# A change to a kernel

A Trainium2 kernel in raw Bass. Each change is traced through the code before it is run; then its result is given, and at the end why.

## The inputs

From the reference program:

~~~python
kernel_name = 'mk_decoder_postln_d1_seqx_r4_e0d5b6'
~~~

The reference program's inputs, by name, type and shape:

~~~text
x: float32 [2, 1024, 256]
ctx_1024: float32 [2, 77, 256]
mask_BxSxS2_ik1: int32 [2, 1024, 77]
L0_attn_Wq: float32 [256, 256]
L0_attn_Wk: float32 [256, 256]
L0_attn_Wv: float32 [256, 256]
L0_xattn_Wq: float32 [256, 256]
L0_xattn_bq: float32 [256]
L0_xattn_Wk: float32 [256, 256]
L0_xattn_bk: float32 [256]
L0_xattn_Wv: float32 [256, 256]
L0_xattn_bv: float32 [256]
L0_xattn_Wo: float32 [256, 256]
L0_xattn_bo: float32 [256]
L0_ffn_Wg: float32 [256, 8]
L0_ffn_bg: float32 [8]
L0_ffn_W1: float32 [8, 256, 512]
L0_ffn_b1: float32 [8, 512]
L0_ffn_W2: float32 [8, 512, 256]
L0_ffn_b2: float32 [8, 256]
L0_ffn_gamma: float32 [256]
L0_ffn_beta: float32 [256]
~~~

## The kernel

This version passes the check below. Parts that the changes do not touch are left out, as marked.

~~~python
from contextlib import ExitStack
import concourse.bass as bass
from concourse import mybir
ALU = mybir.AluOpType
ACT = mybir.ActivationFunctionType
AX_X = mybir.AxisListType.X
F32 = mybir.dt.float32
BF16 = mybir.dt.bfloat16
I32 = mybir.dt.int32
U32 = mybir.dt.uint32
P = 128
B, S, D = 2, 1024, 256
H, HD = 16, 16
SC = 77
NE, F = 8, 512
NT = B * S // P
C2 = D // P
TG = B * S // 512
# ... lines 19 to 34 left out
VROWS = [min(P, HALF * SC - c * P) for c in range(VC)]
# ... lines 36 to 44 left out
MAXROW = 96
KROWS = 98
# ... lines 47 to 53 left out
LATE = 6
LOADS = len(Q_BLOCKS) + len(K_BLOCKS)
# ... lines 56 to 68 stand in the diff
            return ctx.enter_context(nc.sbuf_tensor(name, shape, dt))
        def sem(name):
            return ctx.enter_context(nc.semaphore(name))
        bank = [ctx.enter_context(nc.psum_tensor(f"bank{i}", [P, 512], F32)) for i in range(4, 8)]
        quad = ctx.enter_context(nc.psum_tensor("quad", [P, 4, 512], F32))
        bank = [quad[:, i, :] for i in range(4)] + [b[:, :] for b in bank]
        scratch = {w: nc.dram_tensor(f"{w}_parts", (2 * B, 3, HD, 2 * GH * S), BF16, kind="Internal").ap()
# ... lines 76 to 102 stand in the diff
        ctxT = context.enter_context(nc.sbuf_tensor("ctxT", [P, C2, B * SC], F32))
        k2T = context.enter_context(nc.sbuf_tensor("k2T", [P, 2, B * SC], F32))
# ... lines 105 to 107 left out
        topi = sb("topi", [P, NT, 8], U32)
        topf = sb("topf", [P, NT, 8])
        pick = sb("pick", [P, 2, NT, NE])
        chosen = sb("chosen", [P, NT, NE], BF16)
# ... lines 112 to 125 stand in the diff
        kbd = sb("kbd", [P, B, 2, 8, SC])
        vbd = sb("vbd", [P, B, 2, VC, P])
        xbeta = [kbd[:, :, :, :, :].rearrange("p b h e s -> p (b h e s)"), vbd[:, :, :, :, :].rearrange("p b h c q -> p (b h c q)")]
        xbeta = [v[:, 0:HT * D].rearrange("p (n d) -> p n d", d=D) for v in xbeta]
# ... lines 130 to 140 left out
        def sb1(name, shape, dt=F32):
            return first.enter_context(nc.sbuf_tensor(name, shape, dt))
        xT = sb1("xT", [P, C2, B * S])
        v_all = sb1("v_all", [P, NGRP, KT, GH, VW])
        qstack1, kstack1 = sb1("qstack1", [P, 2, GH, 512], BF16), sb1("kstack1", [P, GH, S], BF16)
        parts = sb1("parts", [P, RING, 3, 512], BF16)
# ... lines 147 to 153 stand in the diff
        probs = sb1("probs", [P, PR, 512])
        outT = sb1("outT", [P, 512])
        rden = sb1("rden", [P, 16])
        first.close()
        early = ctx.enter_context(ExitStack())
        def sbe(name, shape, dt=F32):
            return early.enter_context(nc.sbuf_tensor(name, shape, dt))
# ... lines 161 to 168 left out
        second = ctx.enter_context(ExitStack())
        def sb2(name, shape, dt=F32):
            return second.enter_context(nc.sbuf_tensor(name, shape, dt))
# ... lines 172 to 177 left out
        pT = sb2("pT", [P, 2, VC, 512])
# ... lines 179 to 187 stand in the diff
        hl = sb("hl", [P, 2, FC, P], BF16)
        ysb = sb("ysb", [P, YB, D])
        b2 = sb("b2", [P, NE, D])
        yg = sb("yg", [P, HT, 2, D])
# ... lines 192 to 194 left out
        qk_ready, hi_done, rest_done, mid_done, parts_done, low_done = map(sem, ("qk_ready", "hi_done", "rest_done", "mid_done", "parts_done", "low_done"))
# ... lines 196 to 200 left out
        neg_hi, neg_parts, neg_turned, neg_rows = map(sem, ("neg_hi", "neg_parts", "neg_turned", "neg_rows"))
        neg_loaded = sem("neg_loaded")
        scores_ready, probs_ready, probs_used = map(sem, ("scores_ready", "probs_ready", "probs_used"))
        o_copied, o_turned, o_recip, o_normed = map(sem, ("o_copied", "o_turned", "o_recip", "o_normed"))
# ... lines 205 to 207 left out
        chain, root_wanted, root_done = map(sem, ("chain", "root_wanted", "root_done"))
        last_shifted, last_divided = sem("last_shifted"), sem("last_divided")
        x1_done, x1_turned, x1T_done, x1b_done = map(sem, ("x1_done", "x1_turned", "x1T_done", "x1b_done"))
        v2_placed, v2_zeroed = sem("v2_placed"), sem("v2_zeroed")
        q2_ready, q2_done = sem("q2_ready"), sem("q2_done")
        s2_ready, s2_taken, s2_max, s2_shifted, p2_exp = map(sem, ("s2_ready", "s2_taken", "s2_max", "s2_shifted", "p2_exp"))
        s2_summed, s2_recip, p2_done, p2_turned, pT_done = map(sem, ("s2_summed", "s2_recip", "p2_done", "p2_turned", "pT_done"))
        o2_ready, o2T_done = sem("o2_ready"), sem("o2T_done")
        y2_ready, y2_done = sem("y2_ready"), sem("y2_done")
        x2_done, x2_turned, x2T_done, xrow_done, xlow_done = map(sem, ("x2_done", "x2_turned", "x2T_done", "xrow_done", "xlow_done"))
        logits_ready, gap_done, gap_exp, stat_done, mom_done = map(sem, ("logits_ready", "gap_done", "gap_exp", "stat_done", "mom_done"))
# ... lines 219 to 221 left out
        w_fetched = [sem("w1_fetched"), sem("w2_fetched")]
# ... lines 223 to 238 stand in the diff
        X1_BANK, Q2_BANK = [0, 6, 6, 6], [2, 6, 6, 6]
# ... lines 240 to 252 stand in the diff
        def job_of(u):
            n = EARLY_JOBS - 1 + u
            return n if EARLY_JOBS <= n < QK_JOBS else None
        V_BANK = [6 + m % 2 for m in range(V_JOBS)]
        def unit_slot(k):
            return (k // 2) % 2
        def await_outputs(eng, h):
            for i in range(YB):
                eng.wait_ge(ys_stored[i], 16 * len(range(i, (h + 1) * HB, YB)))
        def load_outputs(eng, h, i):
            src = ys[h][4 * P * i:4 * P * (i + 1), :].rearrange("(n p j) d -> p n (j d)", n=2, j=2)
            eng.dma_start(yg[:, 2 * i:2 * i + 2, :, :].rearrange("p n j d -> p n (j d)"), src).then_inc(yg_loaded[i], 16)
        @block.sync
        def _(sp):
            sp.dma_start(w_in["wq"][:, :, :], t["wqT"].rearrange("(c p) n -> p c n", p=P)).then_inc(w_loaded[0], 16)
# ... lines 268 to 270 left out
            for g in range(2):
                load_input(g)
                if g == 0:
                    for i, n in enumerate(("wk", "wv")):
                        sp.dma_start(w_in[n][:, :, :], t[n + "T"].rearrange("(c p) n -> p c n", p=P)).then_inc(w_loaded[i + 1], 16)
# ... lines 276 to 347 left out
                sp.wait_ge(w_stored[k], NE * 16)
# ... lines 349 to 362 stand in the diff
                        sp.wait_ge(out_done, n + 1)
                    else:
# ... lines 365 to 382 stand in the diff
            sp.wait_ge(mixed, 2)
            for i in range(0, HT // 2, 2):
                load_outputs(sp, 1, i)
# ... lines 386 to 389 left out
        def _(pe):
            def project(n, c):
# ... lines 392 to 398 left out
                mm = pe.matmul(bank[QK_BANK[n]], w_in[("wq", "wk")[w]][:, c, half * P:half * P + P], xT[:, c, g * 512:g * 512 + 512],
                               start=(c == 0), stop=(c == C2 - 1))
                if c == C2 - 1:
                    mm.then_inc(qk_ready, 1)
            def project_v(m, steps):
# ... lines 404 to 414 left out
                for step in steps:
                    i, c = step // C2, step % C2
                    tok = g * 512 + (2 * pair + i) * P
                    mm = pe.matmul(bank[V_BANK[m]][:, i * D:(i + 1) * D], xT[:, c, tok:tok + P], w_in["wv"][:, c, :],
# ... lines 419 to 421 left out
            def project_k2(half):
# ... lines 423 to 425 left out
                for c in range(C2):
                    mm = pe.matmul(bank[6][:, half * B * SC:(half + 1) * B * SC], w_in["cwk"][:, c, half * P:half * P + P], ctxT[:, c, :],
# ... lines 428 to 430 left out
            def project_v2(b):
                for c in range(C2):
                    mm = pe.matmul(bank[7][0:SC, b * D:(b + 1) * D], ctxT[:, c, b * SC:(b + 1) * SC], w_in["cwv"][:, c, :],
# ... lines 434 to 436 left out
            def max_pair(u, k, p, halves=(0, 1)):
# ... lines 438 to 441 left out
                for e in halves:
                    mm = pe.matmul(bank[2 * (p % 2) + e], q, kstack[slot][0:MAXROW, j, e * 512:e * 512 + 512],
# ... lines 444 to 455 left out
            def scores(u, k, i):
                slot, half, kt, j = unit_slot(k), k % 2, i // 4, i % 4
                pe.wait_ge(probs_ready, u * STEPS + i + 1)
                mm = pe.matmul(bank[4 + i % 2], kstack[slot][0:KROWS, j, kt * P:kt * P + P],
# ... lines 460 to 508 left out
            def project_q2(g, half):
                if half == 0:
                    pe.wait_ge(x1T_done, g * 2 + 2)
                for c in range(C2):
                    mm = pe.matmul(bank[Q2_BANK[g] + half], w_in["cwq"][:, c, half * P:half * P + P], x1T[:, c, :], start=(c == 0), stop=(c == C2 - 1))
                mm.then_inc(q2_ready, 1)
            def scores2(n, half):
# ... lines 516 to 527 left out
                for e in (2 * half, 2 * half + 1):
                    mm = pe.matmul(bank[e][:, 0:4 * SC], q2T[:, half, i * P:i * P + P],
# ... lines 530 to 548 left out
            def values2(g, half, queries=slice(0, 4 * P)):
# ... lines 550 to 555 left out
                for c in range(VC):
                    mm = pe.matmul(bank[6 + half][:, queries], vbd[0:VROWS[c], g // 2, half, c, :], pT[0:VROWS[c], half, c, queries],
                                   start=(c == 0), stop=(c == VC - 1))
                if queries.stop == 4 * P:
                    mm.then_inc(o2_ready, 1)
            def project_o2(g):
                pe.wait_ge(o2T_done, g * 2 + 2)
                for i in range(4):
                    for c in range(C2):
                        mm = pe.matmul(bank[6 + i // 2][:, (i % 2) * D:(i % 2 + 1) * D], o2T[:, c, i * P:i * P + P], w_in["cwo"][:, c, :],
                                       start=(c == 0), stop=(c == C2 - 1))
                    mm.then_inc(y2_ready, 1)
            def turn_x2(g):
                pe.wait_ge(x2_done, g * 4 + 4)
                pe.wait_ge(q2_done, min(2 * g + 6, 2 * TG))
                if g == TG - 2:
                    pe.wait_ge(s2_taken, NT)
                for c in range(C2):
                    for i in range(4):
                        tr = pe.transpose(bank[X2_BANK[g] + c][:, i * P:i * P + P], xres[:, 4 * g + i, c * P:c * P + P], ident[:, :])
                    tr.then_inc(x2_turned, 1)
# ... lines 577 to 583 stand in the diff
                for i in range(4):
                    tr = pe.transpose(bank[3][:, i * P:i * P + P], xres[:, NT - 4 + i, c * P:c * P + P], ident[:, :])
                tr.then_inc(x2_turned, 1)
            def logits2(g):
                pe.wait_ge(x2T_done, 2 * g + 2)
                if g == TG - 2:
                    pe.wait_ge(s2_taken, NT)
                elif g:
                    pe.wait_ge(logits_taken, g)
                for i in range(4):
                    for c in range(C2):
                        mm = pe.matmul(LOGITS[g][:, i * NE:(i + 1) * NE], x2T[:, c, i * P:(i + 1) * P], wg[:, c, :],
                                       start=(c == 0), stop=(c == C2 - 1))
                mm.then_inc(logits_ready, 1)
            def rank(g):
                h = g // 2
                pe.wait_ge(chosen_done, g + 1)
# ... lines 601 to 604 left out
                for i in range(4):
                    n = 4 * (g % 2) + i
                    pe.matmul(RANKS[h][:, n, :], before16[:, :], chosen[:, 4 * g + i, :], start=(n == 0), stop=True, skip_group_check=True)
# ... lines 608 to 613 stand in the diff
            when0 = [pairs0[3 * m:3 * m + 3] for m in range(4)] + [pairs0[12 + 2 * m:14 + 2 * m] for m in range(4)]
# ... lines 615 to 684 left out
            for n in range(NT):
# ... lines 686 to 701 left out
                if i == 3 and g < TG - 1:
                    values2(g, 0)
                    if n == NT - 5:
                        pe.wait_ge(s2_taken, NT - 2)
# ... lines 706 to 710 left out
                    project_o2(g)
# ... lines 712 to 717 stand in the diff
                pe.wait_ge(xb_loaded[m % XB], 16 * (m // XB) + 16)
# ... lines 719 to 724 left out
                tr.then_inc(xb_turned, 1)
            def hidden(m):
                h, i = m // HB, m % HB
                pe.wait_ge(tab_done, h + 1)
                e = pe.value_load(tab[0:1, h, i:i + 1], min_val=0, max_val=NE - 1)
                if m == 0:
                    pe.wait_ge(w_loaded_all, 32)
                    pe.wait_ge(s2_taken, NT)
# ... lines 733 to 737 left out
                for fc in range(FC):
                    terms = [(half, part, c) for c in range(C2) for half, part in ((0, 0), (0, 1), (1, 0))]
                    for k, (half, part, c) in enumerate(terms):
                        mm = pe.matmul(bank[m % 3][:, fc * P:(fc + 1) * P], w1[:, bass.ds(e, 1), half, c, fc * P:(fc + 1) * P].rearrange("p o f -> p (o f)"),
# ... lines 742 to 744 left out
            def output(m, e):
# ... lines 746 to 751 left out
                for k, (a, half, fc) in enumerate(terms):
                    mm = pe.matmul(bank[Y_BANK[m % 2]][:, 0:D], a[:, m % 2, fc, :],
                                   w2[:, bass.ds(e, 1), half, fc, :].rearrange("p o d -> p (o d)"), start=(k == 0), stop=(k == len(terms) - 1))
                mm.then_inc(y_ready, 1)
# ... lines 756 to 761 left out
            for m in range(BLOCKS):
# ... lines 763 to 769 left out
                elif m == 2:
                    logits2(TG - 1)
# ... lines 772 to 777 stand in the diff
                dve.wait_ge(hi_done, n + 1)
# ... lines 779 to 805 left out
            def negate(u, k):
                m, hi, low = rowmax[:, k % 2, :], negparts[:, k % 2, 0:16], negparts[:, k % 2, 16:32]
# ... lines 808 to 829 left out
            def link(ins):
                dve.wait_ge(chain, mark(ins))
            roots = [0]
            MEAN, VAR, RSTD, T0, T1, ROOT = range(6)
            def start_moments(lo, hi):
                row = [lnv[:, i, lo:hi] for i in range(8)]
# ... lines 836 to 845 left out
            def root_moments(lo, hi):
                row = [lnv[:, i, lo:hi] for i in range(8)]
# ... lines 848 to 855 left out
            def add_attention(tiles):
                marks = {}
# ... lines 858 to 904 left out
            def residual2(g):
                dve.wait_ge(x1b_done, 4 * g + 4)
                for i in range(5):
                    n = 4 * g + i
                    if i < 4:
                        dve.wait_ge(y2_ready, (n | 1) + 1)
                        dve.tensor_tensor(xres[:, n, :], bank[6 + i // 2][:, (i % 2) * D:(i % 2 + 1) * D], xres[:, n, :], ALU.add).then_inc(y2_done, 1)
# ... lines 912 to 915 left out
            def norm_x2(g):
                for n in range(4 * g, 4 * g + 4):
                    dve.tensor_scalar(xres[:, n, :], xres[:, n, :], lnv[:, MEAN, n:n + 1], lnv[:, RSTD, n:n + 1],
                                      ALU.subtract, ALU.mult).then_inc(x2_done, 1)
            def top_two(g):
                tiles = slice(4 * g, 4 * g + 4)
                dve.wait_ge(logits_ready, g + 1)
                dve.tensor_tensor(logits[:, tiles, :], LOGITS[g].rearrange("p (n e) -> p n e", e=NE),
                                  bg[:, :].rearrange("p (o e) -> p o e", o=1).to_broadcast([P, 4, NE]), ALU.add).then_inc(logits_taken, 1)
# ... lines 925 to 930 left out
                link(mx)
                link(dve.tensor_copy(topf[:, tiles, :], topi[:, tiles, :]))
                for j in range(2):
                    pk = dve.tensor_tensor(pick[:, j, tiles, :], iota[:, 0:NE].rearrange("p (o e) -> p o e", o=1).to_broadcast([P, 4, NE]),
# ... lines 935 to 942 stand in the diff
                total = ranked[:, HT, :]
                dve.wait_ge(ranks_ready, 2 * h + 2)
                dve.tensor_copy(ranked[:, :, :], RANKS[h]).then_inc(ranks_taken, 1)
                dve.wait_ge(ranks_taken, h + 1)
                link(dve.tensor_tensor(fill[:, :, :], total.rearrange("p (e o) -> p e o", o=1).to_broadcast([P, NE, 8]),
                                       efull[:, :].rearrange("p (o j) -> p o j", o=1).to_broadcast([P, NE, 8]), ALU.is_gt))
                link(dve.tensor_reduce(count, fill[:, :, :], AX_X, ALU.add))
                link(dve.tensor_tensor(fill[:, :, :], upto[:, :, :], count.rearrange("p (o e) -> p o e", o=1).to_broadcast([P, NE, NE]), ALU.mult))
                link(dve.tensor_reduce(ends, fill[:, :, :], AX_X, ALU.add))
                link(dve.tensor_tensor(starts, ends, count, ALU.subtract))
                link(dve.scalar_tensor_tensor(spot[:, :, :], starts.rearrange("p (o e) -> p o e", o=1).to_broadcast([P, HT, NE]), float(P),
                                              ranked[:, 0:HT, :], ALU.mult, ALU.add))
# ... lines 955 to 967 stand in the diff
                link(dve.tensor_scalar(gw[:, tiles, 3], gw[:, tiles, 1], 1.0, None, ALU.add))
                link(dve.reciprocal(gw[:, tiles, 2], gw[:, tiles, 3]))
                link(dve.tensor_tensor(gw[:, tiles, 3], gw[:, tiles, 1], gw[:, tiles, 2], ALU.mult))
            def low_x2(g):
# ... lines 972 to 982 stand in the diff
                    dve.wait_ge(y_ready, m - 1)
# ... lines 984 to 986 left out
            def keep_y(m):
# ... lines 988 to 992 left out
                if m >= YB:
                    dve.wait_ge(ys_stored[m % YB], 16 * (m // YB))
                dve.tensor_tensor(ysb[:, m % YB, :], bank[Y_BANK[m % 2]][:, 0:D],
                                  b2[:, bass.ds(e, 1), :].rearrange("p o d -> p (o d)"), ALU.add).then_inc(y_done, 1)
            def mix(g):
                h = g // 2
                for n in range(4 * g, 4 * g + 4):
                    dve.wait_ge(yg_loaded[n % HT // 2], 16 * h + 16)
                    ins = dve.scalar_tensor_tensor(acc[:, n, :], yg[:, n % HT, 0, :], gw[:, n, 2:3], xres[:, n, :], ALU.mult, ALU.add)
                link(ins)
                for n in range(4 * g, 4 * g + 4):
                    ins = dve.scalar_tensor_tensor(acc[:, n, :], yg[:, n % HT, 1, :], gw[:, n, 3:4], acc[:, n, :], ALU.mult, ALU.add)
# ... lines 1005 to 1060 left out
            for n in range(NT):
# ... lines 1062 to 1065 left out
                if i == 1:
# ... lines 1067 to 1070 left out
                    if g == TG - 1:
                        last_divide(n + 1)
# ... lines 1073 to 1078 stand in the diff
                    bn = residual2(g - 1)
                    link(bn)
# ... lines 1081 to 1084 left out
                    place(0)
                if n + FAR < NT:
# ... lines 1087 to 1092 stand in the diff
                    bn = add_attention((KT + 6, KT + 7))
                    link(bn)
                    start_moments(KT, NT)
                elif n == 3:
# ... lines 1097 to 1106 left out
            def group_stats(k, g):
                dve.wait_ge(mixed if k == 0 else normed, g + 1)
                for n in range(4 * g, 4 * g + 4):
                    dve.bn_stats(stats[:, n, :], acc[:, n, :]).then_inc(stat_done, 1)
                dve.wait_ge(stat_done, 4 * ORDER.index((k, g)) + 4)
                start_moments(4 * g, 4 * g + 4)
            def first_norm(g):
                root_moments(4 * g, 4 * g + 4)
                dve.wait_ge(xb_done, g + 1)
                tiles = range(4 * g, 4 * g + 4)
                for n in tiles:
                    ins = dve.scalar_tensor_tensor(acc[:, n, :], acc[:, n, :], lnv[:, MEAN, n:n + 1], rows["gamma"][:, :], ALU.subtract, ALU.mult)
                link(ins)
                for n in tiles:
                    ins = dve.scalar_tensor_tensor(acc[:, n, :], acc[:, n, :], lnv[:, RSTD, n:n + 1], xbeta[n // HT][:, n % HT, :], ALU.mult, ALU.add)
                ins.then_inc(normed, 1)
            def last_moments(g):
                lo, hi = 4 * g, 4 * g + 4
                root_moments(lo, hi)
                dve.scalar_tensor_tensor(lnv[:, 6, lo:hi], lnv[:, MEAN, lo:hi], -1.0, lnv[:, RSTD, lo:hi], ALU.mult, ALU.mult).then_inc(mom_done, 1)
            def last_norm(g):
                root_moments(4 * g, 4 * g + 4)
                for n in range(4 * g, 4 * g + 4):
# ... lines 1130 to 1136 stand in the diff
                if m == 0:
# ... lines 1138 to 1140 left out
                elif m == 1:
                    low_x2(TG - 2)
                elif m == 2:
                    low_x2(TG - 1)
                elif m == 3:
# ... lines 1146 to 1151 stand in the diff
                    if m == MIX[g]:
# ... lines 1153 to 1171 left out
        def _(act):
            def high(n):
# ... lines 1174 to 1177 left out
            def keep_values(m):
# ... lines 1179 to 1184 left out
                                        bank[V_BANK[m]][:, i * D:(i + 1) * D].rearrange("p (g j d) -> p g j d", g=NG, d=HD), ACT.Copy)
# ... lines 1186 to 1192 stand in the diff
            soon += [(rows[n][:, :], t[n].rearrange("(o n) -> o n", o=1).to_broadcast([P, D])) for n in ("cbv", "cbo", "gamma", "beta")]
# ... lines 1194 to 1201 left out
            for m in range(4):
                high(4 + m)
                keep_values(m)
                if m == 1:
                    for i in range(RING):
                        act.wait_ge(parts_stored[i], 48)
                    for row, part, n in K_BLOCKS:
                        src = scratch["k"][0:1, part:part + n, :, :].rearrange("o r d (g s) -> g (o r d) s", g=2)[0]
                        act.dma_start(kstack[0][row:row + n * HD, :, :].rearrange("p j s -> p (j s)"), src).then_inc(stack_loaded[0], 16)
# ... lines 1211 to 1227 left out
            def keep_turned(n):
# ... lines 1229 to 1231 left out
                for j, chunks in enumerate(TURNS):
# ... lines 1233 to 1237 left out
                    rows_ = VROWS[c]
# ... lines 1239 to 1355 left out
            await_outputs(act, 1)
# ... lines 1357 to 1361 left out
        def _(pool):
# ... lines 1363 to 1365 left out
            pool.wait_ge(v_zeroed, 2)
# ... lines 1367 to 1374 stand in the diff
            pool.wait_ge(probs_ready, 2)
# ... lines 1376 to 1400 left out
            step(pool.tensor_scalar(cap[:, :, :], cap[:, :, :], NO_CAP, MASKED, ALU.add, ALU.add))
            pool.wait_ge(k2_done, 1)
            for b in range(B):
                for half in range(2):
                    step(pool.tensor_tensor(kbd[:, b, half, :, :],
# ... lines 1406 to 1415 stand in the diff
                raw, two, src, dst = WEIGHTS[k]
                pool.dma_start(raw[:, :].rearrange("p (c f) -> p c f", c=src.shape[2]), src[e]).then_inc(w_fetched[k], 16)
            def split_weights(e, k):
# ... lines 1419 to 1426 left out
                pool.wait_ge(w_split, 2 * m + 2)
# ... lines 1428 to 1455 stand in the diff
                pool.wait_ge(s2_max, n + 1)
                sc = sc2[:, n % SR, :, :]
                pool.tensor_tensor(sc, sc, over_heads(max2[:, n % SR, :]), ALU.subtract).then_inc(s2_shifted, 1)
            def divide(n):
                pool.wait_ge(s2_recip, n + 1)
                sc = sc2[:, n % SR, :, :]
                pool.tensor_tensor(sc, sc, over_heads(inv2[:, n % SR, :]), ALU.mult).then_inc(p2_done, 1)
# ... lines 1463 to 1470 left out
            for n in range(NT - 3):
                g, i = n // 4, n % 4
                if i == 1:
                    divide(n + 1)
# ... lines 1475 to 1487 stand in the diff
                    shift(n + FAR)
                if i in (1, 2) and g < TG - 1:
                    add_bias2(4 * g + 2 + 2 * i)
# ... lines 1491 to 1503 stand in the diff
                pool.wait_ge(o2_ready, 2 * TG)
# ... lines 1505 to 1517 stand in the diff
                    for k, at in enumerate((MIX, FIRST)):
                        if m == at[g] + 1:
# ... lines 1520 to 1522 left out
def kernel(**inputs):
# ... lines 1524 to 1529 left out
    arrays = {
# ... lines 1531 to 1535 left out
        "x": x, "xT": np.ascontiguousarray(x.T),
        "wqT": np.ascontiguousarray(np.asarray(inputs["L0_attn_Wq"]).T),
        "wkT": np.ascontiguousarray(np.asarray(inputs["L0_attn_Wk"]).T),
# ... lines 1539 to 1546 stand in the diff
    t = {n: nc.dram_tensor(f"in_{n}", a.shape, mybir.dt.from_np(a.dtype), kind="ExternalInput").ap() for n, a in arrays.items()}
    t["out"] = nc.dram_tensor("out_y", (B * S, D), F32, kind="ExternalOutput").ap()
    build(nc, t)
    r = run(nc, [{f"in_{n}": a for n, a in arrays.items()}], core_ids=[0])
    return r.results[0]["out_y"].reshape(B, S, D)
~~~

## The check

Each version is built for the chip and then run in the instruction-level simulator with its race detector on. The run must end, and the outputs must be finite and agree with the reference within bounds. A version can fail by a data race, a semaphore race, a deadlock, NaN or inf, wrong values, a read of memory that it has not written, or a refusal by the build. The simulator fills memory that was never written with NaN and refuses most reads of bytes that still belong to an earlier tile.

## Change 1, to the kernel above

~~~diff
--- before.py
+++ after.py
@@ -56,13 +56,13 @@
 FC = F // P
 HT = NT // 2
 HB = (2 * S + NE * (P - 1)) // P
-XROWS = HB * P
-FILLS = 4
 XB, YB = 8, 6
-XW = D + 2
+QS = 2 * HT
 RING = 4
 LEAD = 6
 FREE = 320
+ROUND = float(2 ** 23)
+FULL = 1.0e5
 def build(nc, t):
     with ExitStack() as ctx:
         def sb(name, shape, dt=F32):
@@ -76,27 +76,27 @@
                    for w in "qk"}
         w1d = nc.dram_tensor("w1_split", (P, NE, 2 * C2 * F), BF16, kind="Internal").ap()
         w2d = nc.dram_tensor("w2_split", (P, NE, 2 * FC * D), BF16, kind="Internal").ap()
-        xs = [nc.dram_tensor(f"x_sorted{h}", (XROWS, XW), F32, kind="Internal").ap() for h in range(2)]
+        xs = [nc.dram_tensor(f"x_rows{h}", (S, 2 * D), BF16, kind="Internal").ap() for h in range(2)]
         ys = [nc.dram_tensor(f"y_tokens{h}", (2 * S, D), F32, kind="Internal").ap() for h in range(2)]
         ident = sb("ident", [P, P])
         ident16 = sb("ident16", [P, P], BF16)
         block8 = sb("block8", [P, 8])
-        iota = sb("iota", [P, HB])
-        slots = sb("slots", [P, NT])
+        iota = sb("iota", [P, P])
+        marks = sb("marks", [P, 2, QS])
         before = sb("before", [P, P])
         before16 = sb("before16", [P, P], BF16)
         ones16 = sb("ones16", [P, P], BF16)
         wqkv = sb("wqkv", [P, 3, C2, D])
         w_in = {n: wqkv[:, i, :, :] for i, n in enumerate(("wq", "wk", "wv"))}
-        w_in.update({n: sb(n, [P, C2, D]) for n in ("cwq", "cwk", "cwv", "cwo")})
+        cross_w = sb("cross_w", [P, 4, C2, D])
+        w_in.update({n: cross_w[:, i, :, :] for i, n in enumerate(("cwq", "cwk", "cwv", "cwo"))})
+        onehot = cross_w[:, 1:3, :, :].rearrange("p a c d -> p (a c d)").bitcast(BF16).rearrange("p (q r) -> p q r", q=QS)
         x2T = wqkv[:, 0:2, :, :].rearrange("p a c d -> p (a c d)").rearrange("p (c q) -> p c q", c=C2)
         xres = sb("xres", [P, NT, D])
-        attn_all = sb("attn_all", [P, NT * XW])
-        attn = attn_all[:, 0:NT * D].rearrange("p (a k q c) -> p a k q c", a=4, k=4, q=4)
-        acc = attn_all[:, 0:NT * D].rearrange("p (n d) -> p n d", d=D)
-        xsend = attn_all[:, :].rearrange("p (n d) -> p n d", d=XW)
-        xrow = attn_all[:, :].bitcast(BF16).rearrange("p (n d) -> p n d", d=2 * XW)
-        tag = xsend[:, :, D:XW]
+        attn_all = sb("attn_all", [P, NT * D])
+        attn = attn_all[:, :].rearrange("p (a k q c) -> p a k q c", a=4, k=4, q=4)
+        acc = attn_all[:, :].rearrange("p (n d) -> p n d", d=D)
+        xrow = attn_all[:, :].bitcast(BF16).rearrange("p (n d) -> p n d", d=2 * D)
         stats = sb("stats", [P, NT, 6])
         lnv = sb("lnv", [P, 8, NT])
         context = ctx.enter_context(ExitStack())
@@ -112,14 +112,18 @@
         spot = sb("spot", [P, HT, NE])
         ranked = sb("ranked", [P, HT + 1, NE])
         spots = sb("spots", [P, 2, HT, NE])
-        rowf = sb("rowf", [P, 2, NT])
-        rowof = sb("rowof", [P, 2, NT], U32)
+        rowf = sb("rowf", [P, 2, HT])
+        third = sb("third", [P, 4, QS])
+        which = sb("which", [P, QS, HB], BF16)
+        entry = sb("entry", [P, QS, 2, HB], BF16)
+        listed = sb("listed", [P, 6, HB])
+        source = sb("source", [P, 2, HB], U32)
         gw = sb("gw", [P, NT, 4])
         fill = sb("fill", [P, NE, 8])
         blocks = sb("blocks", [P, 3, NE])
         past = sb("past", [P, HB, NE - 1])
         table = sb("table", [P, 2, HB])
-        dest = sb("dest", [P, XB], U32)
+        dest = sb("dest", [P, 2, HB], U32)
         tab = sb("tab", [P, 2, HB], I32)
         efull = sb("efull", [P, NE])
         upto = sb("upto", [P, NE, NE])
@@ -147,7 +151,6 @@
         rest = sb1("rest", [P, 2, 512])
         qstack = [sb1("qstack0", [P, 2, GH, 512], BF16), qstack1]
         kstack = [sb1("kstack0", [P, GH, S], BF16), kstack1]
-        blank = sb1("blank", [P, XW])
         negrows = sb1("negrows", [32, 2, P], BF16)
         rowmax = sb1("rowmax", [P, 2, 16])
         negparts = sb1("negparts", [P, 2, 32], BF16)
@@ -179,9 +182,7 @@
         o2T = sb2("o2T", [P, 2, 512])
         logits = sb2("logits", [P, NT, NE])
         second.close()
-        xb32 = sb("xb", [P, XB, XW])
-        xb = xb32[:, :, :].bitcast(BF16)
-        xtag = xb32[:, :, D:XW]
+        xb = sb("xb", [P, XB, 2 * D], BF16)
         xbT = sb("xbT", [P, 3, 4, P], BF16)
         hid = sb("hid", [P, 2, FC, P])
         hh = sb("hh", [P, 2, FC, P], BF16)
@@ -223,16 +224,15 @@
         out_done = sem("out_done")
         w_split, w_loaded_all, b2_loaded = map(sem, ("w_split", "w_loaded_all", "b2_loaded"))
         w_stored = [sem("w1_stored"), sem("w2_stored")]
-        zeros_set = sem("zeros_set")
-        filled, scattered = [sem(f"filled{h}") for h in range(2)], [sem(f"scattered{h}") for h in range(2)]
-        chosen_done, ranks_ready, ranks_taken, row_done, tab_done = map(sem, ("chosen_done", "ranks_ready", "ranks_taken", "row_done", "tab_done"))
+        rows_stored = [sem(f"rows_stored{h}") for h in range(2)]
+        onehot_done, lists_ready, lists_taken, lists_done = map(sem, ("onehot_done", "lists_ready", "lists_taken", "lists_done"))
+        chosen_done, ranks_ready, ranks_taken, tab_done = map(sem, ("chosen_done", "ranks_ready", "ranks_taken", "tab_done"))
         xb_loaded = [sem(f"xb_loaded{i}") for i in range(XB)]
         xb_turned, xbT_done = sem("xb_turned"), sem("xbT_done")
         h_ready, hid_done, hh_done, hl_done = map(sem, ("h_ready", "hid_done", "hh_done", "hl_done"))
         y_ready, y_done = sem("y_ready"), sem("y_done")
         ys_stored = [sem(f"ys_stored{i}") for i in range(YB)]
         yg_loaded = [sem(f"yg_loaded{i}") for i in range(HT // 2)]
-        dest_done = sem("dest_done")
         mixed, normed = sem("mixed"), sem("normed")
         block = ctx.enter_context(nc.Block())
         ORDER = [(0, 0), (1, 0), (0, 1), (1, 1), (0, 2), (0, 3), (1, 2), (1, 3)]
@@ -240,13 +240,13 @@
         START2 = (2, 3, 5)
         LOGITS = [bank[i][:, c:c + 4 * NE] for i, c in ((0, FREE), (0, FREE), (2, 0), (3, 0))]
         RANKS = [bank[3][:, c:c + (HT + 1) * NE].rearrange("p (n e) -> p n e", e=NE) for c in (FREE, 128)]
+        LISTS = bank[3][:, 400:400 + 2 * HB]
         Y_BANK = (6, 7)
         SCORED = (9, 13)
         X2_BANK = (6, 6, 0)
         BLOCKS = 2 * HB
         MIX, FIRST, LAST = (HB + 6, HB + 12), (HB + 9, HB + 15), (HB + 12, HB + 18)
         FETCHED = HB + 9
-        SPREAD1 = [5 + j // 2 if j < HT else 1 + j for j in range(2 * HT)]
         JOBS = [(g, w, half) for b in range(B) for half in range(2) for g in (2 * b, 2 * b + 1) for w in (0, 1)]
         QK_JOBS, V_JOBS, EARLY_JOBS = 4 * TG, 2 * TG, 8
         QK_BANK = [(4, 5, 0, 1)[n % 4] if n < EARLY_JOBS else 7 for n in range(QK_JOBS)]
@@ -349,14 +349,10 @@
             sp.wait_ge(o_normed, UNITS + 1)
             sp.dma_start(w1[:, :, :, :, :].rearrange("p e h c f -> p (e h c f)"), w1d.rearrange("p e n -> p (e n)")).then_inc(w_loaded_all, 16)
             sp.dma_start(w2[:, :, :, :, :].rearrange("p e h c f -> p (e h c f)"), w2d.rearrange("p e n -> p (e n)")).then_inc(w_loaded_all, 16)
-            def load_block(m):
-                h, i = m // HB, m % HB
-                if i == 0:
-                    sp.wait_ge(scattered[h], 16 * 2 * HT)
-                if m >= XB:
-                    sp.wait_ge(xb_turned, m - XB + 1)
-                    sp.wait_ge(dest_done, m - XB + 1)
-                sp.dma_start(xb32[:, m % XB, :], xs[h][i * P:(i + 1) * P, :]).then_inc(xb_loaded[m % XB], 16)
+            def store_rows(g):
+                sp.wait_ge(xlow_done, 4 * g + 4)
+                rows_ = xs[g // 2].rearrange("(n p) d -> p n d", p=P)[:, 4 * (g % 2):4 * (g % 2) + 4, :]
+                sp.dma_start(rows_, xrow[:, 4 * g:4 * g + 4, :]).then_inc(rows_stored[g // 2], 16)
             def store_tiles(g):
                 for n in range(4 * g, 4 * g + 4):
                     if g < TG - 1:
@@ -365,18 +361,15 @@
                         sp.wait_ge(last_done, n - (NT - 4) + 1)
                     sp.dma_start(out_v[:, n, :], acc[:, n, :]).then_inc(out_stored, 16)
             out_v = t["out"].rearrange("(n p) d -> p n d", p=P)
-            sp.wait_ge(s2_ready, NT)
-            sp.wait_ge(q2_ready, 2 * TG)
-            for m in range(LEAD):
-                load_block(m)
+            for g in range(2):
+                store_rows(g)
             sp.wait_ge(o2_ready, 2 * TG)
             sp.dma_start(b2[:, :, :].rearrange("p e d -> p (e d)"), t["b2"].rearrange("(o e) d -> o (e d)", o=1).to_broadcast([P, NE * D])).then_inc(b2_loaded, 16)
-            for m in range(LEAD, BLOCKS):
-                load_block(m)
-                if m == FETCHED:
-                    await_outputs(sp, 0)
-                    for i in range(HT // 2):
-                        load_outputs(sp, 0, i)
+            for g in range(2, TG):
+                store_rows(g)
+            await_outputs(sp, 0)
+            for i in range(HT // 2):
+                load_outputs(sp, 0, i)
             store_tiles(0)
             store_tiles(1)
             await_outputs(sp, 1)
@@ -577,7 +570,7 @@
             def turn_last(c):
                 if c == 0:
                     pe.wait_ge(x2_done, NT)
-                    pe.wait_ge(tab_done, 1)
+                    pe.wait_ge(lists_taken, 1)
                     pe.wait_ge(s2_taken, NT)
                 else:
                     pe.wait_ge(x2T_done, 2 * TG - 1)
@@ -608,6 +601,12 @@
                     later = chosen[:, 4 * g + i:4 * g + i + 1, :].to_broadcast([P, HT - n, NE])
                     mm = pe.matmul(RANKS[h][:, n + 1:HT + 1, :], ones16[:, :], later, start=(n == 0), stop=True, skip_group_check=True)
                 mm.then_inc(ranks_ready, 1)
+            def lists(h):
+                pe.wait_ge(onehot_done, h + 1)
+                pe.wait_ge(s2_taken, NT)
+                for q in range(QS):
+                    mm = pe.matmul(LISTS, onehot[:, q, :], entry[:, q, :, :].rearrange("p k b -> p (k b)"), start=(q == 0), stop=(q == QS - 1))
+                mm.then_inc(lists_ready, 1)
             pairs = [(1, p) for p in range(AHEAD, 16)] + [(2, p) for p in range(AHEAD - 1)]
             when = [pairs[2 * m:2 * m + 2] for m in range(KT)]
             pairs0 = [(1, p) for p in range(AHEAD0, 16)] + pairs[16 - AHEAD:]
@@ -712,6 +711,8 @@
                 elif n in (NT - 3, NT - 1):
                     for half in range(2):
                         values2(g, half, slice((i - 1) * P, (i + 1) * P))
+                elif n == NT - 2:
+                    lists(0)
             turn_x2(TG - 2)
             logits2(TG - 2)
             def turn_block(m):
@@ -772,6 +773,8 @@
                 elif m == 4:
                     rank(2)
                     rank(3)
+                elif m == 7:
+                    lists(1)
         @block.vector
         def _(dve):
             def split_rest(n):
@@ -935,8 +938,6 @@
                                            topf[:, tiles, j:j + 1].to_broadcast([P, 4, NE]), ALU.is_equal)
                 link(pk)
                 dve.tensor_tensor(chosen[:, tiles, :], pick[:, 0, tiles, :], pick[:, 1, tiles, :], ALU.add).then_inc(chosen_done, 1)
-                dve.tensor_copy(tag[:, tiles, 0], slots[:, tiles])
-                dve.tensor_copy(tag[:, tiles, 1], topf[:, tiles, 0])
             def place(h):
                 tiles = slice(HT * h, HT * h + HT)
                 count, ends, starts = (blocks[:, i, :] for i in range(3))
@@ -955,13 +956,41 @@
                 for j in range(2):
                     ml = dve.tensor_tensor(spots[:, j, :, :], pick[:, j, tiles, :], spot[:, :, :], ALU.mult)
                 link(ml)
-                link(dve.tensor_reduce(rowf[:, :, tiles], spots[:, :, :, :], AX_X, ALU.add))
-                dve.tensor_copy(rowof[:, :, tiles], rowf[:, :, tiles]).then_inc(row_done, 1)
+                link(dve.tensor_reduce(rowf[:, :, :], spots[:, :, :, :], AX_X, ALU.add))
                 link(dve.tensor_tensor(past[:, :, :], ends[:, 0:NE - 1].rearrange("p (o e) -> p o e", o=1).to_broadcast([P, HB, NE - 1]),
                                        iota[:, 0:HB].rearrange("p (i o) -> p i o", o=1).to_broadcast([P, HB, NE - 1]), ALU.is_le))
                 link(dve.tensor_reduce(table[:, h, :], past[:, :, :], AX_X, ALU.add))
                 dve.tensor_copy(tab[:, h, :], table[:, h, :]).then_inc(tab_done, 1)
                 dve.tensor_tensor(gw[:, tiles, 0], top[:, tiles, 1], top[:, tiles, 0], ALU.subtract).then_inc(gap_done, 1)
+            def make_onehot(h):
+                row = rowf[:, :, :].rearrange("p j n -> p (j n)")
+                shifted, rounded, blk, pos = (third[:, i, :] for i in range(4))
+                link(dve.tensor_scalar(shifted, row, -(P - 1) / 2, 1.0 / P, ALU.add, ALU.mult))
+                link(dve.tensor_scalar(rounded, shifted, ROUND, None, ALU.add))
+                link(dve.tensor_scalar(blk, rounded, -ROUND, None, ALU.add))
+                link(dve.scalar_tensor_tensor(pos, blk, -float(P), row, ALU.mult, ALU.add))
+                if h:
+                    dve.wait_ge(lists_ready, h)
+                dve.tensor_tensor(onehot, iota[:, :].rearrange("p (o r) -> p o r", o=1).to_broadcast([P, QS, P]),
+                                  pos.rearrange("p (q o) -> p q o", o=1).to_broadcast([P, QS, P]), ALU.is_equal)
+                link(dve.tensor_tensor(which[:, :, :], iota[:, 0:HB].rearrange("p (o b) -> p o b", o=1).to_broadcast([P, QS, HB]),
+                                       blk.rearrange("p (q o) -> p q o", o=1).to_broadcast([P, QS, HB]), ALU.is_equal))
+                for k in range(2):
+                    en = dve.tensor_tensor(entry[:, :, k, :], which[:, :, :],
+                                           marks[:, k, :].rearrange("p (q o) -> p q o", o=1).to_broadcast([P, QS, HB]), ALU.mult)
+                en.then_inc(onehot_done, 1)
+            def read_lists(h):
+                high, low, second, tile, token, empty = (listed[:, i, :] for i in range(6))
+                dve.wait_ge(lists_ready, h + 1)
+                dve.tensor_copy(listed[:, 0:2, :], LISTS.rearrange("p (k b) -> p k b", k=2)).then_inc(lists_taken, 1)
+                dve.wait_ge(lists_taken, h + 1)
+                dve.tensor_scalar(empty, high, 0.0, FULL, ALU.is_equal, ALU.mult)
+                link(dve.tensor_scalar(second, high, 32.0, None, ALU.is_gt))
+                link(dve.scalar_tensor_tensor(tile, second, -32.0, high, ALU.mult, ALU.add))
+                link(dve.scalar_tensor_tensor(token, tile, float(P), low, ALU.mult, ALU.add))
+                dve.tensor_scalar(source[:, h, :], token, -float(P), 0.0, ALU.add, ALU.max).then_inc(lists_done, 1)
+                link(dve.scalar_tensor_tensor(tile, token, 2.0, second, ALU.mult, ALU.add))
+                dve.scalar_tensor_tensor(dest[:, h, :], tile, -2.0 * P, empty, ALU.add, ALU.add).then_inc(lists_done, 1)
             def weigh(h):
                 tiles = slice(HT * h, HT * h + HT)
                 dve.wait_ge(gap_exp, h + 1)
@@ -972,11 +1001,6 @@
                 for n in range(4 * g, 4 * g + 4):
                     dve.wait_ge(xrow_done, n + 1)
                     dve.tensor_tensor(xrow[:, n, D:2 * D], xres[:, n, :], xrow[:, n, 0:D], ALU.subtract).then_inc(xlow_done, 1)
-            def send_rows(m):
-                h, i, r = m // HB, m % HB, m % XB
-                dve.wait_ge(xb_loaded[r], 16 * (m // XB) + 16)
-                dve.scalar_tensor_tensor(dest[:, r:r + 1], xtag[:, r, 1:2], table[:, h, i:i + 1], xtag[:, r, 0:1],
-                                         ALU.not_equal, ALU.add).then_inc(dest_done, 1)
             def split_hidden(m):
                 dve.wait_ge(hid_done, FC * m + FC)
                 if m >= 2:
@@ -1073,6 +1097,7 @@
                     sum_probs(n + 2)
                     if g == TG - 1:
                         last_divide(n + 2)
+                        read_lists(0)
                 elif i in (0, 3) and 1 < n + 1 < NT:
                     sum_probs(n + 1)
                 if i == 0 and g:
@@ -1087,6 +1112,7 @@
                     take(n + FAR)
                 if n + FAR == NT - 1:
                     last_shift()
+                    make_onehot(0)
                 if n + FAR in SCORED:
                     top_two(SCORED.index(n + FAR))
                 if n == 2:
@@ -1130,7 +1156,6 @@
                     dve.tensor_scalar(acc[:, n, :], acc[:, n, :], lnv[:, MEAN, n:n + 1], lnv[:, RSTD, n:n + 1],
                                       ALU.subtract, ALU.mult).then_inc(last_done, 1)
             for m in range(BLOCKS):
-                send_rows(m)
                 split_hidden(m)
                 if m:
                     keep_y(m - 1)
@@ -1146,6 +1171,10 @@
                     top_two(TG - 1)
                 elif m == 5:
                     place(1)
+                elif m == 6:
+                    make_onehot(1)
+                elif m == 8:
+                    read_lists(1)
                 elif m == 7:
                     weigh(1)
                 for g in range(2):
@@ -1186,7 +1215,7 @@
                 cp.then_inc(v_done, 1)
             soon = [(w_in[n][:, :, :], t[n].rearrange("(c p) n -> p c n", p=P)) for n in ("cwk", "cwv")]
             soon += [(ctxT[:, :, :], t["ctxT"].rearrange("(c p) n -> p c n", p=P)),
-                     (block8[:, :], t["block8"]), (iota[:, :], t["iota"]), (slots[:, :], t["slots"]),
+                     (block8[:, :], t["block8"]), (iota[:, :], t["iota"]), (marks[:, :, :], t["marks"]),
                      (cbq[:, :], t["cbq"].rearrange("(h p) -> p h", p=P)), (cbk[:, :], t["cbk"].rearrange("(h p) -> p h", p=P)),
                      (wg[:, :, :], t["wg"].rearrange("(c p) n -> p c n", p=P)),
                      (bg[:, :], t["bg"].rearrange("(o n) -> o n", o=1).to_broadcast([P, NE]))]
@@ -1367,8 +1396,6 @@
             for i in range(2):
                 pool.memset(kstack[i][MAXROW:P, :, :], 1.0).then_inc(ones_set, 1)
                 pool.wait_ge(ones_set, i + 1)
-            pool.memset(blank[:, 0:D], 0.0)
-            pool.memset(blank[:, D:XW], 2.0 * S).then_inc(zeros_set, 1)
             pool.memset(credit[:, 0:1], 0.0).then_inc(max_taken, 2)
             pool.wait_ge(max_taken, 2)
             pool.memset(credit[:, 1:2], 0.0).then_inc(probs_ready, 2)
@@ -1406,10 +1433,6 @@
                                             k2T[:, half, b * SC:(b + 1) * SC].rearrange("p (o s) -> p o s", o=1).to_broadcast([P, 8, SC]),
                                             block8[:, :].rearrange("p (h o) -> p h o", o=1).to_broadcast([P, 8, SC]), ALU.mult))
             assert count[0] == MASK_STEPS
-            def fill_sorted(h, i):
-                lo, hi = i * HB // FILLS, (i + 1) * HB // FILLS
-                pool.dma_start(xs[h].rearrange("(r p) c -> p r c", p=P)[:, lo:hi, :],
-                               blank[:, :].rearrange("p (o c) -> p o c", o=1).to_broadcast([P, hi - lo, XW])).then_inc(filled[h], 16)
             WEIGHTS = ((w1raw, w1two, t["w1"].rearrange("e (c p) f -> e p c f", p=P), w1d),
                        (w2raw, w2two, t["w2"].rearrange("e (c p) f -> e p c f", p=P), w2d))
             def fetch_weights(e, k):
@@ -1428,28 +1451,19 @@
                 pool.dma_start(dst[:, e, :], two[:, :, :].rearrange("p h n -> p (h n)")).then_inc(w_stored[k], 16)
             pool.wait_ge(v_done, V_JOBS)
             pool.wait_ge(qk_ready, QK_JOBS)
-            pool.wait_ge(zeros_set, 1)
             for k in range(2):
                 fetch_weights(0, k)
             for e in range(NE):
-                fill_sorted(e // FILLS, e % FILLS)
                 for k in range(2):
                     split_weights(e, k)
                     if e + 1 < NE:
                         fetch_weights(e + 1, k)
-            for h in range(2):
-                pool.wait_ge(filled[h], 16 * FILLS)
             def root(k, lo, hi):
                 pool.wait_ge(root_wanted, k)
                 pool.tensor_tensor(lnv[:, 5, lo:hi], lnv[:, 1, lo:hi], power[:, lo:hi], ALU.pow).then_inc(root_done, 1)
             def add_bias2(n):
                 pool.wait_ge(x1_done, n // 4 * 4 + 4)
                 pool.tensor_tensor(xres[:, n, :], x1[:, n % 4, :], rows["cbo"][:, :], ALU.add).then_inc(x1b_done, 1)
-            def scatter(n, j):
-                h = n // HT
-                pool.wait_ge(row_done, h + 1)
-                pool.wait_ge(xlow_done, n + 1)
-                pool.indirect_dma_start(xs[h], bass.IndirectOffsetOnAxis(ap=rowof[:, j, n:n + 1], axis=0), xsend[:, n, :], None).then_inc(scattered[h], 16)
             def over_heads(v):
                 return v.rearrange("p (h o) -> p h o", o=1).to_broadcast([P, H, SC])
             def shift(n):
@@ -1475,13 +1489,6 @@
                     divide(n + 2)
                 elif i in (0, 3) and n:
                     divide(n + 1)
-                if n == NT - 5:
-                    for k in range(2):
-                        for j in range(2):
-                            scatter(k, j)
-                elif n == NT - 4:
-                    for j in range(2):
-                        scatter(2, j)
                 if i == 0 and g:
                     root(2 + g, 4 * g - 4, 4 * g)
                 if n + FAR < NT - 1:
@@ -1491,13 +1498,21 @@
                     add_bias2(4 * g + 3 + 2 * i)
                 if n == 2:
                     root(2, KT, NT)
-            for k in range(3, HT):
-                for j in range(2):
-                    scatter(k, j)
+            def gather_block(m):
+                h, i = m // HB, m % HB
+                if i == 0:
+                    pool.wait_ge(rows_stored[h], 16 * 2)
+                    pool.wait_ge(lists_done, 2 * h + 2)
+                if m == 0:
+                    pool.wait_ge(s2_ready, NT)
+                    pool.wait_ge(q2_ready, 2 * TG)
+                if m >= XB:
+                    pool.wait_ge(xb_turned, m - XB + 1)
+                pool.indirect_dma_start(xb[:, m % XB, :], None, xs[h], bass.IndirectOffsetOnAxis(ap=source[:, h, i:i + 1], axis=0)).then_inc(xb_loaded[m % XB], 16)
             def send_block(m):
                 h = m // HB
                 pool.wait_ge(y_done, m + 1)
-                pool.indirect_dma_start(ys[h], bass.IndirectOffsetOnAxis(ap=dest[:, m % XB:m % XB + 1], axis=0), ysb[:, m % YB, :], None, bounds_check=2 * S - 1, oob_is_err=False).then_inc(ys_stored[m % YB], 16)
+                pool.indirect_dma_start(ys[h], bass.IndirectOffsetOnAxis(ap=dest[:, h, m % HB:m % HB + 1], axis=0), ysb[:, m % YB, :], None, bounds_check=2 * S - 1, oob_is_err=False).then_inc(ys_stored[m % YB], 16)
             def add_beta(g):
                 pool.wait_ge(x2_done, 4 * g + 4)
                 pool.wait_ge(s2_ready, NT)
@@ -1505,13 +1520,13 @@
                 own = slice(4 * (g % 2), 4 * (g % 2) + 4)
                 pool.tensor_tensor(xbeta[g // 2][:, own, :], xres[:, 4 * g:4 * g + 4, :],
                                    rows["beta"][:, :].rearrange("p (o d) -> p o d", o=1).to_broadcast([P, 4, D]), ALU.add).then_inc(xb_done, 1)
+            for m in range(LEAD):
+                gather_block(m)
             root(6, NT - 4, NT)
             for m in range(BLOCKS):
+                if m + LEAD < BLOCKS:
+                    gather_block(m + LEAD)
                 send_block(m)
-                for j, at in enumerate(SPREAD1):
-                    if at == m:
-                        pool.wait_ge(h_ready, m + 4)
-                        scatter(HT + j // 2, j % 2)
                 if m in (HB - 3, HB - 1, HB + 1, HB + 3):
                     add_beta((m - (HB - 3)) // 2)
                 for g in range(2):
@@ -1539,8 +1554,9 @@
         "wvT": np.ascontiguousarray(np.asarray(inputs["L0_attn_Wv"]).T),
         "ident": np.eye(P, dtype=np.float32),
         "block8": np.repeat(np.eye(8, dtype=np.float32), HD, axis=0),
-        "iota": np.tile(np.arange(HB, dtype=np.float32), (P, 1)),
-        "slots": np.arange(NT * P, dtype=np.float32).reshape(NT, P).T % S * 2,
+        "iota": np.tile(np.arange(P, dtype=np.float32), (P, 1)),
+        "marks": np.stack([np.tile(np.concatenate([np.arange(1, HT + 1), np.arange(33, 33 + HT)]), (P, 1)),
+                           np.tile(np.arange(P)[:, None], (1, QS))], axis=1).astype(np.float32),
         "before": np.triu(np.ones((P, P), np.float32), 1),
     }
     nc = bacc.Bacc("TRN2", target_bir_lowering=False, num_devices=1)
~~~

### Trace

1. Hunks in order.
- Constants: `XROWS`, `FILLS`, `XW` go; `QS = 2 * HT`, `ROUND = float(2 ** 23)` and `FULL = 1.0e5` come.
- DRAM `xs` becomes (S, 2D) BF16, one row per token.
- SBUF: `iota` widens to [P, P]; `marks` replaces `slots`; `cross_w` merges four weights, and `onehot` aliases entries 1 and 2; `attn_all` narrows; `tag` and `xsend` go; `third`, `which`, `entry`, `listed`, `source` arrive; `dest` is [P, 2, HB]; `blank` goes; `xb` is BF16.
- Semaphores: fill, scatter, row and dest ones go; `rows_stored`, `onehot_done`, `lists_ready`, `lists_taken`, `lists_done` come.
- `LISTS` is bank 3, columns from 400.
- SP: `store_rows` replaces `load_block`.
- PE: `turn_last` waits on `lists_taken`; `lists(0)` and `lists(1)` are added.
- DVE: `make_onehot` and `read_lists` are added; `send_rows` and tag copies go.
- Pool: fills and scatters go; `gather_block` comes; `send_block` reads the new `dest`.
- Host arrays `iota` and `marks`.

2. Sizes. HB = (2048 + 8·127)//128 = 3064//128 = 23, BLOCKS = 46, QS = 16. `onehot` needs 16·128·2 = 4096 bytes; entries 1 and 2 of `cross_w` hold 2·2·256·4 = 4096 bytes. These are `cwk` and `cwv`, read only by `project_k2` and `project_v2`. The scores consumed by DVE before `make_onehot(0)` depend on those projections through `k2_done` and `kbd`, and PE issues its matmuls in order. The alias holds.

3. Bank 3 columns. `RANKS` take 320..392 and 128..200, `LOGITS[3]` takes 0..32, `LISTS` takes 400..446. Would the `start` of `lists` spoil an open rank group? The Trainium skill's PSUM page says that a first matmul clears written bits over the whole bank and quadrants, not data. The half-0 rank group has been copied by `place(0)` before `make_onehot(0)` can give `onehot_done` 1; the half-1 group is issued at m == 4, and `place(1)` at m == 5 reads it before `make_onehot(1)` at m == 6. So no group is split. `turn_last` overwrites bank 3 only after `lists_taken` 1.

4. Could `read_lists(0)` deadlock? DVE calls it in the `i == 1` branch with g = 3, n = 13, after both `last_divide` calls. PE issues `lists(0)` at n = 14 after `onehot_done` 1 and `s2_taken` 16. `make_onehot(0)` comes with the last `take`, at `n + FAR == NT - 1`; pool's loop over `range(NT - 3)` points to FAR = 3, so n = 12. FAR's own line and some PE waits of n = 14 are left out, so this order is plausible rather than fully printed.

5. `store_rows(g)` waits `xlow_done` 4g+4, both halves of each row being written by then (`xrow_done`, then `xlow_done`). `gather_block` waits 32 on `rows_stored[h]`, the total of its two DMAs, and `lists_done` 2h+2, both increments of `read_lists(h)`. Slot reuse waits `xb_turned` m-7 for m ≥ 8. The first gather also waits for `s2_ready` and `q2_ready`, replacing the same SP waits that guarded the slot space. Reusing `listed[:, 3]` (`tile`) after `source` is read from `token`: the earlier reader of `tile` finished at a link. These close.

6. Values through `make_onehot`. A row is `128*b + r`, with b the block and r the position. `shifted` = (row − 63.5)/128 = b + (r − 63.5)/128, within ±0.497 of b. Adding 2^23 in fp32 is meant to round to an integer. A middle trip: row 300 gives 236.5/128 = 1.848; 8388609.848 lies above 2^23, spacing 1, and rounds to 8388610; `blk` = 2, `pos` = 300 − 256 = 44. Right. The last row, 2943: 2879.5/128 = 22.496, `blk` = 22, `pos` = 127. Right.

7. Is the first trip right too? Row 0: `shifted` = −63.5/128 = −0.496. The sum 8388607.504 lies below 2^23, where fp32 spacing is 0.5, so it rounds to 8388607.5. `rounded` is stored in F32 `third`, so nothing recovers it. `blk` = −0.5 and `pos` = 64 + 0 = 64. The same happens whenever `shifted` < −0.25, that is r − 63.5 < −32, so rows 0 to 31 of block 0. Row 32 gives −0.246, which rounds to 0 and is right.

8. Effect: `which` compares `iota` 0..22 with −0.5 and is zero throughout, so `entry` is zero. No mark reaches slots 0..31 of block 0. There `LISTS` gives `high` = 0, `low` = 0. Then `empty` = 1.0e5, `token` = 0, `source` = max(−128, 0) = 0, `dest` = −256 + 100000 = 99744. That exceeds `bounds_check=2 * S - 1` = 2047 with `oob_is_err=False`, so these slots are treated as padding.

9. Do real tokens sit in rows 0..31? `starts` = `ends − count` is 0 for the first non-empty expert; ranks come from `before`, strictly triangular, so they begin at 0. With 2048 assignments over 8 experts in a half, row 0 is always taken and the next rows nearly surely. Their outputs are therefore never written into `ys[h]`, an Internal DRAM tensor whose only printed writer is `send_block`; no fill is printed.

10. `load_outputs` reads all of `ys[h]` into `yg`, unwritten rows included. The waits on `ys_stored` count DMAs, not rows, so nothing stalls. `mix` multiplies `yg` by `gw` and adds to `xres`: unwritten DRAM holds NaN. Were that memory zero instead, the result would be wrong values.

11. Forecast: the synchronisation closes as far as printed. The rounding fault is certain on every schedule, in both halves, and it leaves rows of `ys` unwritten. NaN entering `mix` is the expected first sign, with a reported unwritten read as the near alternative.

Verdict before the run: it produces NaN or inf (chance of passing: 5 in 100).

### Result

The version produced NaN or inf.

~~~text
NonfiniteError: y_tokens0 has 8192 nan elements, 6.25%
~~~

## Trying a fix

Step 7 found this fault. The message's 8192 NaN elements in `y_tokens0` are 32 rows of `D` = 256; its 6.25% fits one `load_outputs` read of 4·P = 512 rows. `ROUND` must keep every sum, including the negative `shifted` ones, where fp32 spacing is 1.

~~~diff
--- before.py
+++ after.py
@@ -62,5 +62,5 @@
 LEAD = 6
 FREE = 320
-ROUND = float(2 ** 23)
+ROUND = float(3 * 2 ** 22)
 FULL = 1.0e5
 def build(nc, t):
~~~

`ROUND` becomes 12582912, so sums run from about 12582911.504 to 12582934.496, inside 2^23 to 2^24, where spacing is 1. Row 0 now gives `blk` = 0 and `pos` = 0; row 2943 still gives 22 and 127. Both uses of the constant and both halves are mended, with no new space or semaphore count. The remaining risk is a fault in the second half or in left-out ordering that the NaN stop hid. Chance of passing: 88 in 100.

The patched version passed the check.

The patched version passed, so the one-line change to `ROUND` cures the fault in the check; it was not run on a chip. It alters a constant only and gives up neither an overlap nor any part of the change. The pass also runs the second half, `lists(1)` and `read_lists(1)`, which the forecast held open. No other printed line uses `ROUND`.

## Why change 1 failed

The deciding rule is fp32 spacing: adding and subtracting a constant is sure to round to the nearest integer while every sum lies where the spacing is 1. Just below 2^23 the spacing is 0.5, so with that constant a negative value can come back as a half; here every `shifted` below −0.25 did. The Trainium skill's VectorE page gives fp32 compute. Before the change nothing was rounded: `rowof` held the whole row number and went straight to the scatter. On a chip the same tokens' outputs would be dropped and stale DRAM mixed in (not run).

The trace in hindsight. The forecast was right, and step 7 decided it. Step 11 is false in "NaN entering `mix` is the expected first sign": the message names `y_tokens0`, the tensor that `load_outputs` reads before `mix`. The result also settles step 9's "nearly surely": all 32 rows held real assignments in half 0. It also settles step 10's zero-memory alternative. Step 4 took FAR = 3 by inference and relied on left-out PE waits, as it said; the patched version ran to the end without a deadlock. The failing run showed the fault in half 0 only; the patched version's pass covers the outputs of both halves.

To carry over. When a kernel rounds by adding and subtracting a large constant, compute the smallest and the largest sum and the fp32 spacing at both. With 2^23, anything negative leaves the exact sum below 2^23, where fp32 still holds halves, so the rounding is no longer sure. Then follow the misrounded index to the rows it leaves unwritten.
